# A change to a kernel

A Trainium2 kernel in Tile for eight cores. Each change is traced through the code before it is run; then its result is given, and at the end why.

## The inputs

From the reference program:

~~~python
kernel_name = 'mk_conv_preact_d1_conv_nhwc256_173335'
~~~

The reference program's inputs, by name, type and shape, before any split over the cores:

~~~text
x: bfloat16 [4, 64, 256, 256]
L0_conv_kw1: bfloat16 [1, 1, 8, 8, 2]
L0_conv_kw2: bfloat16 [1, 1, 8, 8, 2]
L0_conv_qw1: bfloat16 [1, 1, 8, 8, 2]
L0_conv_qw2: bfloat16 [1, 1, 8, 8, 2]
L0_conv_vw1: bfloat16 [1, 1, 8, 8, 2]
L0_conv_vw2: bfloat16 [1, 1, 8, 8, 2]
L0_conv_mix_w1: bfloat16 [1, 1, 32, 32, 2]
L0_conv_mix_w2: bfloat16 [1, 1, 32, 32, 2]
L0_conv_mix_bias: bfloat16 [1]
L0_conv_mix_skip_w: bfloat16 [1, 1]
L0_conv_mix_skip_b: bfloat16 [1]
L0_conv_mix_norm_w: bfloat16 [1]
L0_conv_mix_norm_b: bfloat16 [1]
L0_conv_norm1_w: bfloat16 [1]
L0_conv_norm1_b: bfloat16 [1]
L0_conv_an_w: bfloat16 [1]
L0_conv_an_b: bfloat16 [1]
L0_conv_norm2_w: bfloat16 [1]
L0_conv_norm2_b: bfloat16 [1]
L0_conv_mon_w: bfloat16 [1]
L0_conv_mon_b: bfloat16 [1]
~~~

## The kernel

This version passes the check below. Parts that the changes do not touch are left out, as marked.

~~~python
import numpy as np
import ml_dtypes
from concourse import bass, mybir
from concourse.libnrt import PhysicalAddress, get_dma_mask_from_physical, logical_to_physical_core_id
BF = mybir.dt.bfloat16
F32 = mybir.dt.float32
ACT = mybir.ActivationFunctionType
OP = mybir.AluOpType
AX = mybir.AxisListType
GROUPS = [list(range(8))]
EPS = 1e-5
PIECES = 2
def input_shard_spec():
    return {"x": (None, ("core_a", "core_b", "hbm"), None, None)}
def _constants():
    t = 2 * np.pi / 256
    p = np.arange(128)
    out = {}
    d = np.zeros((128, 2, 65))
    k = np.arange(1, 33)
    for s in range(2):
        a = t * np.outer(2 * p + s, k)
# ... lines 23 to 26 left out
    for wh in range(2):
        a = t * np.outer(128 * wh + p, ky)
        C, S = np.cos(a), np.sin(a)
# ... lines 30 to 57 left out
    pm = np.zeros((32, 3, 33))
    for i in range(32):
        pm[i, 0, i] = 1
# ... lines 61 to 63 left out
    mk = np.zeros((128, 512 + 99))
# ... lines 65 to 83 left out
def kernel(tc, ins, outs):
    nc = tc.nc
    V, S, G, T = nc.vector, nc.scalar, nc.gpsimd, nc.tensor
# ... lines 87 to 93 left out
    with ExitStack() as es:
        pool = es.enter_context(tc.sbuf_pool(name="one", bufs=1))
        wk = es.enter_context(tc.sbuf_pool(name="wk", bufs=2))
        pbig = es.enter_context(tc.psum_pool(name="pbig", bufs=3))
        psm = es.enter_context(tc.psum_pool(name="psm", bufs=2))
        pgp = es.enter_context(tc.psum_pool(name="pgp", bufs=1))
        pfin = es.enter_context(tc.psum_pool(name="pfin", bufs=2))
        cb = pool.tile([128, flat.shape[1]], BF, name="cb")
        cf = pool.tile([128, 256], F32, name="cf")
        o = offs
        nc.scalar.dma_start(out=cb[:, o["dft"] : o["cab"]], in_=cst_d[:, o["dft"] : o["cab"]])
        xt = [pool.tile([128, 8, 512], BF, name=f"x{b}") for b in range(4)]
        def load(b, j, n):
            nc.sync.dma_start(out=xt[b][:, j : j + n], in_=x[b, j : j + n].rearrange("c (p s) w -> p c (s w)", s=2))
        for j in range(4):
# ... lines 109 to 112 left out
        load(1, 0, 8)
        nc.sync.dma_start(out=cb[:, o["cab"] : o["mk"]], in_=cst_d[:, o["cab"] : o["mk"]])
        names = ["norm1_w", "an_w", "norm2_w", "mon_w", "mix_norm_w", "mix_skip_w", "an_b", "mon_b"]
        scr = pool.tile([1, 8], BF, name="scr")
        for j, n in enumerate(names):
            ap = g(n)
            ap = ap[:, :] if len(ap.shape) == 2 else ap[:].unsqueeze(0)
            nc.gpsimd.dma_start(out=scr[0:1, j : j + 1], in_=ap)
        raw8 = pool.tile([8, 6, 16], BF, name="raw8")
        raw32 = pool.tile([32, 2, 64], BF, name="raw32")
        for j, n in enumerate(["qw1", "qw2", "kw1", "kw2", "vw1", "vw2"]):
            nc.gpsimd.dma_start(out=raw8[:, j], in_=g(n)[0, 0].rearrange("i y c -> i (y c)"))
        for j, n in enumerate(["mix_w1", "mix_w2"]):
            nc.gpsimd.dma_start(out=raw32[:, j], in_=g(n)[0, 0].rearrange("i y c -> i (y c)"))
        dft = cb[:, o["dft"] : o["cab"]].rearrange("p (s k) -> p s k", s=2)
        cab = cb[:, o["cab"] : o["iw"]].rearrange("p (w a v m) -> p w a v m", w=2, a=2, v=2)
        iwc = cb[:, o["iw"] : o["ih"]]
        ih = cb[:, o["ih"] : o["idb"]].rearrange("p (s h) -> p s h", s=2)
        idb = cb[:, o["idb"] : o["mk"]]
        mk = cb[:32, o["mk"] : o["mk"] + 512].rearrange("p (a s c y) -> p a s c y", a=4, s=2, c=2)
        pm = cb[:32, o["mk"] + 512 : o["i8"]].rearrange("p (a k) -> p a k", a=3)
        id8 = cb[:, o["i8"] :].rearrange("p (v m) -> p v m", v=2)
        idf, bones = cf[:, 0:128], cf[:, 128:256]
        onf = pool.tile([128, 128], F32, name="onf")
        hof = pool.tile([128, 128], F32, name="hof")
        onb = pool.tile([128, 128], BF, name="onb")
        epst = pool.tile([128, 2], F32, name="epst")
# ... lines 140 to 143 left out
        V.memset(onf[:], 1.0)
        V.memset(hof[:], 0.5)
        NB = 2
        xz = pool.tile([64, 2, 36, 32], BF, name="xz")
        ft = [pool.tile([128, 8, 64], BF, name=f"ft{i}") for i in range(NB)]
        iws = [pool.tile([128, 512], BF, name=f"iw{i}") for i in range(NB)]
        for t in (xz, *ft):
            V.memset(t[:], 0.0)
        def rsqrt(o_, i_, bias=True, scale=1.0):
            S.activation(out=o_, in_=i_, func=ACT.Ln, scale=scale, **({"bias": epst[: o_.shape[0], bias - 1 : bias]} if bias else {}))
            S.activation(out=o_, in_=o_, func=ACT.Exp, scale=-0.5)
        near = pool.tile([128, 3, 4096], BF, name="near")
        far = [pool.tile([128, 4, 4096], BF, name=f"far{i}") for i in range(2)]
        def slot(b, r):
            return near[:, r - 1] if r < 4 else far[b % 2][:, r - 4]
        ex = {}
        ybs = {}
        def phase_a(b):
            e = ex[b] = wk.tile([128, 9, 160], F32, name="ex", bufs=4)
            yb = ybs[b] = wk.tile([128, 16, 64], BF, name="yb", bufs=4)
            mine = e[:, 0].bitcast(BF).rearrange("p (u f) -> p u f", u=16)[:, :, 0:16].rearrange("p u (c k) -> p u c k", c=2)
            mineq = e[:, 0].rearrange("p (u f) -> p u f", u=16)[:, :, 8:10]
            sqs, pys = {}, {}
            def square(i):
                sq = sqs[i] = wk.tile([128, 2, 512], BF, tag="sq", name="sq", bufs=2)
                src = xt[b][:, 2 * i : 2 * i + 2]
                if i % 2 == 0:
                    S.activation(out=sq[:], in_=src, func=ACT.Square)
                else:
                    V.tensor_tensor(out=sq[:], in0=src, in1=src, op=OP.mult)
            def cols(u, s):
                c = s * 256 + (u % 2) * 128
                return slice(c, c + 128)
            square(0)
            for i in range(4):
                if i < 3:
                    square(i + 1)
                ps = pbig.tile([128, 512], F32, tag="big", name="ps_y")
                py = ps[:, 0:264].rearrange("p (u k) -> p u k", u=4)
                for u in range(4):
                    for s in range(2):
                        T.matmul(py[:, u, 0:65], lhsT=xt[b][:, 2 * i + u // 2, cols(u, s)], rhs=dft[:, s], start=s == 0, stop=s == 1)
                yield
                for u in range(4):
                    for s in range(2):
                        T.matmul(py[:, u, 65:66], lhsT=sqs[i][:, u // 2, cols(u, s)], rhs=onb[:, 0:1], start=s == 0, stop=s == 1)
                us = slice(4 * i, 4 * i + 4)
                V.tensor_copy(out=mine[:, us], in_=py[:, :, 0:64].rearrange("p u (c k) -> p u c k", c=2)[:, :, :, 0:8])
                V.tensor_copy(out=mineq[:, us], in_=py[:, :, 64:66])
                S.copy(out=yb[:, us], in_=py[:, :, 0:64])
                if i == 3:
                    with tc.collective(replica_groups=GROUPS, shared_outs=[e[:, 1:9]], sems=64 if b == 0 else 1) as cc:
                        inc = cc.remote_dma_broadcast_einops(e[:, 1:9], e[:, 0], remote_sem=cc.sems[0], repeat="R p f -> S p R f")
                        cc.wait_inc(cc.sems[0], inc, acquire=[e[:, 1:9]])
                yield
        def prepare():
            scf = pool.tile([1, 8], F32, name="scf")
            V.tensor_copy(out=scf[:], in_=scr[:])
            ps = psm.tile([128, 512], F32, tag="sm", name="ps_sc")
            T.matmul(ps[:, 0:8], lhsT=onf[0:1, :], rhs=scf[:], start=True, stop=True)
            sc = pool.tile([128, 24], F32, name="sc")
            V.tensor_copy(out=sc[:, 0:8], in_=ps[:, 0:8])
            n1w, anw, n2w, monw, mnw, sw, anb, monb = [sc[:, j : j + 1] for j in range(8)]
            sw2, bsum, k1, k2, k3, swk1, nswk1, nn, t = [sc[:, j : j + 1] for j in range(8, 17)]
            tt = lambda o_, a, b_, op=OP.mult: V.tensor_tensor(out=o_, in0=a, in1=b_, op=op)
            ts = lambda o_, a, c, op=OP.mult: V.tensor_scalar(out=o_, in0=a, scalar1=c, scalar2=None, op0=op)
            tt(bsum, anb, monb, OP.add)
            tt(k1, mnw, monw)
            tt(k1, k1, n2w)
            tt(t, mnw, mnw)
# ... lines 214 to 218 left out
            tt(k3, t, k2)
            ts(k3, k3, EPS * EPS, OP.add)
            tt(swk1, sw, k1)
            ts(nswk1, swk1, -1.0 / 256)
            tt(nn, n1w, n1w)
            ts(nn, nn, 131072.0)
            psw = psm.tile([128, 512], F32, tag="sm", name="ps_w")
            col = 0
            wcol = {}
            for j, n in enumerate(["q", "k", "v", "m"]):
                m, L = (8, 8) if n != "m" else (32, 32)
                src = raw8[:, 2 * j : 2 * j + 2] if n != "m" else raw32[:]
                src = src.rearrange("i a (y c) -> i a y c", c=2)
                w4 = wk.tile([m, 4, 2, 2, 32], BF, tag="pw", name=f"tt_{n}", bufs=2)
                if L < 32:
                    V.memset(w4[:], 0.0)
                for a in range(4):
                    r = src[:, a % 2, :, a // 2].unsqueeze(1).unsqueeze(1).to_broadcast([m, 2, 2, L])
                    V.tensor_tensor(out=w4[:, a, :, :, 0:L], in0=r, in1=mk[:m, a, :, :, 0:L], op=OP.mult)
                for a in range(2):
                    K = m + 1
                    wcol[n, a] = col
                    top, bot = [w4[:, 2 * a + i].rearrange("i s c y -> i (s c y)") for i in range(2)]
                    T.matmul(psw[:, col : col + K], lhsT=top, rhs=pm[:m, 0, 0:K], start=True, stop=False)
                    T.matmul(psw[:, col : col + K], lhsT=bot, rhs=pm[:m, 1 if n == "m" else 2, 0:K], start=False, stop=True)
                    col += K
            wt = pool.tile([128, col], F32, name="wt")
            V.tensor_copy(out=wt[:], in_=psw[:, 0:col])
            W = {key: wt[:, c0 : c0 + (33 if key[0] == "m" else 9)] for key, c0 in wcol.items()}
            ut = pool.tile([128, 2, 9], F32, name="ut")
            ut2 = pool.tile([128, 2, 9], F32, name="ut2")
            for a, (l, r, l2, r2, op) in enumerate([(("q", 0), ("k", 0), ("q", 1), ("k", 1), OP.add), (("q", 1), ("k", 0), ("q", 0), ("k", 1), OP.subtract)]):
                V.tensor_tensor(out=ut[:, a], in0=W[l], in1=W[r], op=OP.mult)
                V.tensor_tensor(out=ut2[:, a], in0=W[l2], in1=W[r2], op=OP.mult)
                V.tensor_tensor(out=ut[:, a], in0=ut[:, a], in1=ut2[:, a], op=op)
            V.tensor_scalar(out=ut[:], in0=ut[:], scalar1=nn, scalar2=None, op0=OP.mult)
            wv = pool.tile([128, 2, 2, 9], F32, name="wv")
            mp = pool.tile([128, 3, 9], F32, name="mp")
            V.tensor_scalar(out=wv[:, 0].rearrange("p v k -> p (v k)"), in0=wt[:, wcol["v", 0] : wcol["v", 0] + 18], scalar1=n1w, scalar2=None, op0=OP.mult)
            V.tensor_scalar(out=mp[:, 0], in0=W["m", 0][:, 0:9], scalar1=sw, scalar2=None, op0=OP.add)
            m1 = W["m", 1][:, 0:9]
# ... lines 260 to 263 left out
            wk2 = pool.tile([128, 9, 2, 32], BF, name="wk2")
            dg = wk.tile([128, 2, 9, 32], BF, tag="pw", name="dg", bufs=2)
# ... lines 266 to 274 left out
            for t in iws:
                V.tensor_copy(out=t[:], in_=iwc)
            wm = wt[:, wcol["m", 0] : wcol["m", 0] + 66].rearrange("p (v k) -> p v k", v=2)
            return dict(anw=anw, sw=sw, sw2=sw2, bsum=bsum, k1=k1, k2=k2, k3=k3, swk1=swk1, nswk1=nswk1, ut=ut, wk2=wk2, wm=wm)
        def small(shape, name, dt=F32, bufs=1, **kw):
            return wk.tile(shape, dt, name=name, bufs=bufs, **kw)
        syn = {}
        def phase_b(b, P):
# ... lines 283 to 289 left out
            ps = psm.tile([128, 512], F32, tag="sm", name="ps_g")
# ... lines 291 to 300 left out
            V.tensor_scalar(out=nv, in0=nv, scalar1=0.0, scalar2=None, op0=OP.min)
            rsqrt(r, nv, scale=-1.0)
            sx = small([128, 2, 2, 72], "sx", bufs=1)
            tq = small([128, 2, 72], "tq", bufs=1)
            a0 = small([128, 2, 72], "a0", BF, bufs=1)
            V.tensor_scalar(out=nm, in0=m, scalar1=-1.0, scalar2=None, op0=OP.mult)
            mw = lambda w: mq[:, w, 0:1]
            for w in range(2):
# ... lines 309 to 314 left out
            V.tensor_scalar(out=cr[:, 0].rearrange("p a v m -> p (a v m)"), in0=cab[:, 0].rearrange("p a v m -> p (a v m)"), scalar1=rw(0), scalar2=None, op0=OP.mult)
            V.tensor_scalar(out=cr[:, 1, :, 1], in0=cab[:, 1, :, 1], scalar1=rw(1), scalar2=None, op0=OP.mult)
            V.tensor_tensor(out=r2, in0=r, in1=r, op=OP.mult)
            V.tensor_tensor(out=mr, in0=m, in1=r, op=OP.mult)
            for w in range(2):
                V.tensor_scalar(out=sx[:, w, 0], in0=sqv[:, :, w, 0], scalar1=mw(w), scalar2=None, op0=OP.subtract)
                V.scalar_tensor_tensor(out=sx[:, w, 1], in0=tq[:, w], scalar=nm[:, w : w + 1], in1=sqv[:, :, w, 1], op0=OP.mult, op1=OP.add)
            yv = en.bitcast(BF).rearrange("p n (w f) -> p n w f", w=2)[:, :, :, 0:16].rearrange("p n w (c k) -> p n w c k", c=2)
            pxl = pbig.tile([128, 512], F32, tag="big", name="ps_xl")
            xl = pxl[:, 0:144].rearrange("p (v i k) -> p v i k", v=2, k=9)
# ... lines 325 to 332 left out
            pst = psm.tile([128, 512], F32, tag="sm", name="ps_st")
            for q, rr in enumerate([r, r2]):
                for w in range(2):
                    T.matmul(pst[:, 72 * q : 72 * q + 72], lhsT=rr[:, w : w + 1].to_broadcast([128, 128]), rhs=sx[:, w, q], start=w == 0, stop=w == 1)
            xm = small([128, 64, 8], "xm", BF)
            x0 = small([128, 64], "x0", BF)
            pxm = []
            for hf in range(2):
                px = pbig.tile([128, 512], F32, tag="big", name="ps_xm")
# ... lines 342 to 355 left out
            V.tensor_tensor(out=pp[:], in0=xl, in1=P["ut"][:].unsqueeze(2).to_broadcast([128, 2, 8, 9]), op=OP.mult)
# ... lines 357 to 359 left out
            vs = small([128, 3, 72], "vs")
            musq, vx, rs = [vs[:, j] for j in range(3)]
            S.activation(out=musq, in_=pst[:, 0:72], func=ACT.Square, scale=1.0 / 256)
            V.scalar_tensor_tensor(out=vx, in0=pst[:, 72:144], scalar=1.0 / 256, in1=musq, op0=OP.mult, op1=OP.subtract)
            V.tensor_scalar(out=vx, in0=vx, scalar1=0.0, scalar2=None, op0=OP.max)
            S.copy(out=xm[:, 0:32].rearrange("p n k -> p (n k)"), in_=pxm[0][:, 0:256])
# ... lines 366 to 370 left out
            pxh = pbig.tile([128, 512], F32, tag="big", name="ps_xh")
            xh = pxh[:, 0:384].rearrange("p (v i k) -> p v i k", v=2, k=24)
            yo = yb[:].rearrange("p (i w) (c k) -> p i w c k", w=2, c=2)
            def high(v):
                n = 0
                for w in range(2):
                    for a in range(2):
                        T.matmul(xh[:, v], lhsT=cr[:, w, a, v], rhs=yo[:, :, w, a, 8:32], start=n == 0, stop=n == 3)
                        n += 1
            high(0)
            pgr = psm.tile([128, 512], F32, tag="sm", name="ps_gr")
            for k in range(9):
                T.matmul(pgr[0:8, 0:64], lhsT=pq[:, :, k], rhs=x0[:] if k == 0 else xm[:, :, k - 1], start=k == 0, stop=k == 8)
            prt = psm.tile([128, 512], F32, tag="sm", name="ps_rt")
            T.matmul(prt[0:64, 0:1], lhsT=rs[0:1, 8:72], rhs=onf[0:1, 0:1], start=True, stop=True)
            T.matmul(prt[0:64, 1:2], lhsT=rs[0:1, 0:64], rhs=onf[0:1, 0:1], start=True, stop=True)
            yield
            rst = small([64, 2], "rst")
            V.tensor_copy(out=rst[:], in_=prt[0:64, 0:2])
            pxt = pbig.tile([128, 512], F32, tag="big", name="ps_xt")
            T.matmul(prt[0:64, 64:128], lhsT=x0[:], rhs=P["wk2"][:, 0].rearrange("p a m -> p (a m)"), start=True, stop=True)
            pxt4 = pxt[0:64, 0:512].rearrange("p (a k m) -> p a k m", a=2, k=8)
            for k in range(8):
                T.matmul(pxt4[:, :, k], lhsT=xm[:, :, k], rhs=P["wk2"][:, k + 1], start=True, stop=True)
            lg = small([8, 64], "lg")
            nmx = small([8, 1], "nmx")
            V.tensor_tensor_reduce(out=lg[:], in0=pgr[0:8, 0:64], in1=rs[0:8, 8:72], scale=rst[0:8, 1:2], scalar=-3.0e38, op0=OP.mult, op1=OP.max, accum_out=nmx[:])
            V.tensor_scalar(out=nmx[:], in0=nmx[:], scalar1=-1.0, scalar2=None, op0=OP.mult)
            eb = small([8, 64], "eb", BF)
            S.activation(out=eb[:], in_=lg[:], func=ACT.Exp, bias=nmx[:])
            pdt = psm.tile([128, 512], F32, tag="sm", name="ps_dt")
            T.matmul(pdt[0:64, 0:8], lhsT=eb[:], rhs=idb[0:8, 0:8], start=True, stop=True)
            high(1)
            q8y = lambda ap: ap.rearrange("p (q y) -> p q y", y=8)
            S.activation(out=xz[:, 0, 4:36, 0:8], in_=q8y(pxt[0:64, 0:256]), func=ACT.Copy, scale=rst[:, 0:1])
            V.tensor_scalar(out=xz[:, 1, 4:36, 0:8], in0=q8y(pxt[0:64, 256:512]), scalar1=rst[:, 0:1], scalar2=None, op0=OP.mult)
            V.tensor_scalar(
                out=xz[:, :, 0:4, 0:8], in0=prt[0:64, 64:128].rearrange("p (a q y) -> p a q y", a=2, y=8), scalar1=rst[:, 0:1], scalar2=None, op0=OP.mult
            )
            dt = small([64, 8], "dt", BF)
            V.tensor_copy(out=dt[:], in_=pdt[0:64, 0:8])
            yield
            pxd = psm.tile([128, 512], F32, tag="sm", name="ps_xd")
            xd = pxd[:, 0:144].rearrange("p (v i k) -> p v i k", v=2, k=9)
            for v in range(2):
                for k in range(9):
                    T.matmul(xd[:, v, :, k], lhsT=xz[:, v, 4 * k : 4 * k + 4].rearrange("p q y -> p (q y)"), rhs=dt[:], start=True, stop=True)
            T.matmul(pxd[:, 144:152], lhsT=onb[0:64, 1:2].to_broadcast([64, 128]), rhs=dt[:], start=True, stop=True)
            S.copy(out=xos[:, :, :, 9:33], in_=xh)
            mt = wk.tile([128, 2, 8, 33], F32, tag="pw", name="mt", bufs=2)
            mx = small([128, 8, 33], "mx")
            n2 = mt[:, 0]
            xn = small([128, 2, 8, 9], "xn")
            V.tensor_tensor(out=mt[:], in0=xos[:], in1=P["wm"].unsqueeze(2).to_broadcast([128, 2, 8, 33]), op=OP.mult)
            V.tensor_tensor(out=mx[:], in0=mt[:, 0], in1=mt[:, 1], op=OP.add)
            V.tensor_copy(out=xn[:, 0], in_=xos[:, 0, :, 0:9])
            V.scalar_tensor_tensor(out=xn[:, 1], in0=xos[:, 0, :, 0:9], scalar=P["sw"], in1=mx[:, :, 0:9], op0=OP.mult, op1=OP.add)
            pr = small([128, 4, 8, 9], "pr")
            S.activation(out=pr[:, 0:2], in_=xd, func=ACT.Square)
            V.scalar_tensor_tensor(out=n2, in0=xos[:, 0], scalar=P["sw2"], in1=mx[:], op0=OP.mult, op1=OP.add)
            V.tensor_tensor(out=n2, in0=n2, in1=mx[:], op=OP.mult)
            V.tensor_tensor(out=pr[:, 2:4], in0=xd, in1=xn[:], op=OP.mult)
            sums = small([128, 5, 8], "sums")
            V.tensor_reduce(out=sums[:, 4], in_=n2, axis=AX.X, op=OP.add)
            V.tensor_reduce(out=sums[:, 0:4].rearrange("p a i -> p (a i)"), in_=pr[:].rearrange("p a i k -> p (a i) k"), axis=AX.X, op=OP.add)
            q8 = small([128, 16, 8], "q8", bufs=2)
            es, u0, al, alk, ua, ub, va, cv, t, u, gg, A, nA = [q8[:, j] for j in range(13)]
            S.activation(out=es, in_=pxd[:, 144:152], func=ACT.Square, scale=EPS**0.5)
            pss = psm.tile([128, 512], F32, tag="sm", name="ps_ss")
            sv = pss[:, 0:40].rearrange("p (a i) -> p a i", i=8)
            T.matmul(pss[:, 0:40], lhsT=hof[:], rhs=sums[:].rearrange("p a i -> p (a i)"), start=True, stop=True)
            yield
            V.tensor_tensor(out=t, in0=sv[:, 0], in1=es, op=OP.add)
            rsqrt(al, t, bias=0)
            V.tensor_scalar(out=q8[:, 6:8], in0=sv[:, 0:3:2], scalar1=EPS * EPS, scalar2=None, op0=OP.mult)
            V.tensor_scalar(out=u0, in0=vx[:, 0:8], scalar1=P["k3"], scalar2=None, op0=OP.mult)
            V.scalar_tensor_tensor(out=q8[:, 4:6], in0=sv[:, 1:4:2], scalar=P["k2"], in1=q8[:, 6:8], op0=OP.mult, op1=OP.add)
            V.scalar_tensor_tensor(out=u0, in0=sv[:, 4], scalar=P["k2"], in1=u0, op0=OP.mult, op1=OP.add)
            mxk = small([128, 8, 33], "mxk")
            V.tensor_scalar(out=mxk[:], in0=mx[:], scalar1=P["k1"], scalar2=None, op0=OP.mult)
            prr = pbig.tile([128, 512], F32, tag="big", name="ps_rr")
# ... lines 452 to 458 left out
            syn[b] = (rb, A, {})
            yield
            V.tensor_scalar(out=al, in0=al, scalar1=P["anw"], scalar2=None, op0=OP.mult)
            V.tensor_tensor(out=u, in0=ua, in1=al, op=OP.mult)
            V.scalar_tensor_tensor(out=u, in0=ub, scalar=2.0, in1=u, op0=OP.mult, op1=OP.add)
            V.tensor_tensor(out=u, in0=u, in1=al, op=OP.mult)
            V.tensor_tensor(out=u, in0=u, in1=u0, op=OP.add)
            rsqrt(gg, u, bias=2)
            V.tensor_scalar(out=alk, in0=al, scalar1=P["k1"], scalar2=None, op0=OP.mult)
            ee = small([128, 2, 8, 9], "ee")
            V.tensor_tensor(out=ee[:], in0=xd, in1=q8[:, 2:4].unsqueeze(3).to_broadcast([128, 2, 8, 9]), op=OP.mult)
            V.tensor_tensor(out=mxk[:, :, 0:9], in0=mxk[:, :, 0:9], in1=ee[:, 1], op=OP.add)
            V.tensor_copy(out=mxk[0:1, :, 0], in_=muk[:])
            V.tensor_copy(out=ee[0:1, 0, :, 0], in_=P["bsum"][0:1].to_broadcast([1, 8]))
# ... lines 473 to 476 left out
            V.tensor_scalar(out=A, in0=gg, scalar1=P["swk1"], scalar2=1.0, op0=OP.mult, op1=OP.add)
# ... lines 478 to 483 left out
        def scaled(b, j):
            rb, A, xrs = syn[b]
            if j in xrs:
                return
            xr = xrs[j] = wk.tile([128, 2, 512], BF, name="xr", bufs=2)
            V.tensor_tensor(
                out=xr[:].rearrange("p i (s w) -> p (i s) w", s=2),
                in0=xt[b][:, 2 * j : 2 * j + 2].rearrange("p i (s w) -> p (i s) w", s=2),
                in1=rb[:].unsqueeze(1).to_broadcast([128, 4, 256]),
                op=OP.mult,
            )
        def phase_o(b):
            rb, A, xrs = syn[b]
            nb = b % NB
            fb, iw = ft[nb], iws[nb][:].rearrange("p (c w) -> p c w", c=2)
            gss = {}
            def rows(j):
                gs = gss[j] = small([128, 2, 256], "gs", BF, bufs=2)
                pG = pgp.tile([128, 512], F32, tag="G", name="ps_G")
                for i in range(2):
                    img = 2 * j + i
                    ws = slice(256 * i, 256 * i + 256)
                    T.matmul(pG[64:128, ws], lhsT=fb[:, img], rhs=iw[:, 1], start=True, stop=True)
                    T.matmul(pG[0:64, ws], lhsT=fb[:, img], rhs=iw[:, 0], start=True, stop=True)
                S.copy(out=gs[:].rearrange("p i w -> p (i w)"), in_=pG[:])
            def image(img):
                j, i = img // 2, img % 2
                scaled(b, j)
                pf = pfin.tile([128, 512], F32, tag="fin", name="ps_f")
                T.matmul(pf[:], lhsT=idb, rhs=xt[b][:, img], start=True, stop=False)
                for s in range(2):
                    T.matmul(pf[:, 256 * s : 256 * s + 256], lhsT=ih[:, s], rhs=gss[j][:, i], start=False, stop=s == 1)
                V.scalar_tensor_tensor(out=xt[b][:, img], in0=xrs[j][:, i], scalar=A[:, img : img + 1], in1=pf[:], op0=OP.mult, op1=OP.add)
            rows(0)
            for img in range(8):
                image(img)
                if img % 2 == 0 and img < 6:
                    rows(img // 2 + 1)
                yield
        def phase_s(b):
            NP = 4 if b == 0 else 2
            n = 8 // NP
            bufs = [near[:], far[b % 2][:]]
            with tc.collective(
                replica_groups=GROUPS, shared_outs=bufs, sems=7 * NP, alternate_barrier_sems=True, stream=f"send{b % 2}"
            ) as cc:
                for pc in range(NP):
                    fs = slice(pc * n * 512, (pc + 1) * n * 512)
                    for arm in tc.SwitchCoreId([mybir.EngineType.Pool], n=512):
                        me = arm.logical % 8
                        base = arm.logical - me
                        phys = [logical_to_physical_core_id(base + k, arm.node_id_4) for k in range(8)]
                        masks = [get_dma_mask_from_physical(phys[k], phys[0]) for k in range(8)]
                        if me:
                            pa = PhysicalAddress.from_phys(phys[0], node_id=arm.node_id_4)
                            cc.remote_dma(
                                slot(b, me)[:, fs],
                                xt[b][:, pc * n : (pc + 1) * n].rearrange("p i f -> p (i f)"),
                                remote_sem=cc.sems[7 * pc + me - 1],
                                pid=pa.pnc,
                                routing_id=pa.rid,
                                dma_engine_mask=masks[me],
                            )
                        else:
                            if pc == 0:
                                cc.wait_entry_barrier(synchronizes=bufs)
                            for k in range(1, 8):
                                cc.wait_inc(cc.sems[7 * pc + k - 1], masks[k].bit_count(), acquire=[slot(b, k)[:, fs]])
            with tc.If(pid == 0):
                for rs_ in ([0, 1, 2, 3], [4, 5, 6, 7]):
                    for pc in range(NP):
                        for r in rs_:
                            fs = slice(pc * n * 512, (pc + 1) * n * 512)
                            src = xt[b][:, pc * n : (pc + 1) * n] if r == 0 else slot(b, r)[:, fs].rearrange("p (i f) -> p i f", f=512)
                            c0 = r * 8 + pc * n
                            nc.sync.dma_start(out=out[b, c0 : c0 + n].rearrange("c (p s) w -> p c (s w)", s=2), in_=src)
        def run(steps):
            for _ in steps:
                pass
        def chain(*gs):
            for g_ in gs:
                yield from g_
        def weave(main, filler, plan):
            for i, _ in enumerate(main):
                for _ in range(plan[i] if i < len(plan) else 0):
                    next(filler, None)
        E_ = mybir.EngineType
        with tc.manual_schedule(engines={E_.PE, E_.DVE, E_.Activation}):
            run(phase_a(0))
            P = prepare()
            run(phase_a(1))
            for b in range(2, 4):
                V.tensor_copy(out=xt[b][0:1, 0, 0:1], in_=ex[1][0:1, 0, 149:150])
                load(b, 0, 8)
            later = chain(phase_a(2), phase_a(3))
            weave(phase_b(0, P), later, [0, 0, 0, 0, 0, 0, 0, 0, 0])
            for b in range(4):
                o_steps = phase_o(b)
                if b < 3:
                    if b == 0:
                        filler = o_steps
                        for _ in range(2):
                            next(filler)
                    weave(phase_b(b + 1, P), o_steps, [1, 1, 1, 1, 1, 1, 1, 1, 1])
                run(o_steps)
                if b == 0:
                    run(later)
                phase_s(b)
~~~

## The check

Each version is built for the chip and then run in the instruction-level simulator with its race detector on. The run must end, and the outputs must be finite and agree with the reference within bounds. A version can fail by a data race, a semaphore race, a deadlock, NaN or inf, wrong values, a read of memory that it has not written, or a refusal by the build. The simulator fills memory that was never written with NaN and refuses most reads of bytes that still belong to an earlier tile. Tile gives a tile its slot at its first write; tiles of one tag take their slots in the order in which the code first writes them, while other ready work may be reordered; a deadlock over slots is found when the kernel is built.

## Change 1, to the kernel above

~~~diff
--- before.py
+++ after.py
@@ -112,18 +112,18 @@
         nc.sync.dma_start(out=cf[:], in_=f32_d[:, :])
         load(1, 0, 8)
         nc.sync.dma_start(out=cb[:, o["cab"] : o["mk"]], in_=cst_d[:, o["cab"] : o["mk"]])
-        names = ["norm1_w", "an_w", "norm2_w", "mon_w", "mix_norm_w", "mix_skip_w", "an_b", "mon_b"]
-        scr = pool.tile([1, 8], BF, name="scr")
-        for j, n in enumerate(names):
-            ap = g(n)
-            ap = ap[:, :] if len(ap.shape) == 2 else ap[:].unsqueeze(0)
-            nc.gpsimd.dma_start(out=scr[0:1, j : j + 1], in_=ap)
         raw8 = pool.tile([8, 6, 16], BF, name="raw8")
         raw32 = pool.tile([32, 2, 64], BF, name="raw32")
         for j, n in enumerate(["qw1", "qw2", "kw1", "kw2", "vw1", "vw2"]):
             nc.gpsimd.dma_start(out=raw8[:, j], in_=g(n)[0, 0].rearrange("i y c -> i (y c)"))
         for j, n in enumerate(["mix_w1", "mix_w2"]):
             nc.gpsimd.dma_start(out=raw32[:, j], in_=g(n)[0, 0].rearrange("i y c -> i (y c)"))
+        names = ["norm1_w", "an_w", "norm2_w", "mon_w", "mix_norm_w", "mix_skip_w", "an_b", "mon_b"]
+        scr = pool.tile([1, 8], BF, name="scr")
+        for j, n in enumerate(names):
+            ap = g(n)
+            ap = ap[:, :] if len(ap.shape) == 2 else ap[:].unsqueeze(0)
+            nc.sync.dma_start(out=scr[0:1, j : j + 1], in_=ap)
         dft = cb[:, o["dft"] : o["cab"]].rearrange("p (s k) -> p s k", s=2)
         cab = cb[:, o["cab"] : o["iw"]].rearrange("p (w a v m) -> p w a v m", w=2, a=2, v=2)
         iwc = cb[:, o["iw"] : o["ih"]]
@@ -144,10 +144,10 @@
         V.memset(onf[:], 1.0)
         V.memset(hof[:], 0.5)
         NB = 2
-        xz = pool.tile([64, 2, 36, 32], BF, name="xz")
+        xz = [pool.tile([64, 36, 32], BF, name=f"xz{i}") for i in range(2)]
         ft = [pool.tile([128, 8, 64], BF, name=f"ft{i}") for i in range(NB)]
         iws = [pool.tile([128, 512], BF, name=f"iw{i}") for i in range(NB)]
-        for t in (xz, *ft):
+        for t in (*xz, *ft):
             V.memset(t[:], 0.0)
         def rsqrt(o_, i_, bias=True, scale=1.0):
             S.activation(out=o_, in_=i_, func=ACT.Ln, scale=scale, **({"bias": epst[: o_.shape[0], bias - 1 : bias]} if bias else {}))
@@ -196,17 +196,37 @@
                         inc = cc.remote_dma_broadcast_einops(e[:, 1:9], e[:, 0], remote_sem=cc.sems[0], repeat="R p f -> S p R f")
                         cc.wait_inc(cc.sems[0], inc, acquire=[e[:, 1:9]])
                 yield
-        def prepare():
+        def prepare(P):
+            psw = psm.tile([128, 512], F32, tag="sm", name="ps_w")
+            col = 0
+            wcol = {}
+            for j, n in enumerate(["q", "k", "v", "m"]):
+                m, L = (8, 8) if n != "m" else (32, 32)
+                src = raw8[:, 2 * j : 2 * j + 2] if n != "m" else raw32[:]
+                src = src.rearrange("i a (y c) -> i a y c", c=2)
+                w4 = wk.tile([m, 4, 2, 2, 32], BF, tag="pw", name=f"tt_{n}", bufs=2)
+                if L < 32:
+                    G.memset(w4[:], 0.0)
+                for a in range(4):
+                    r = src[:, a % 2, :, a // 2].unsqueeze(1).unsqueeze(1).to_broadcast([m, 2, 2, L])
+                    G.tensor_tensor(out=w4[:, a, :, :, 0:L], in0=r, in1=mk[:m, a, :, :, 0:L], op=OP.mult)
+                for a in range(2):
+                    K = m + 1
+                    wcol[n, a] = col
+                    top, bot = [w4[:, 2 * a + i].rearrange("i s c y -> i (s c y)") for i in range(2)]
+                    T.matmul(psw[:, col : col + K], lhsT=top, rhs=pm[:m, 0, 0:K], start=True, stop=False)
+                    T.matmul(psw[:, col : col + K], lhsT=bot, rhs=pm[:m, 1 if n == "m" else 2, 0:K], start=False, stop=True)
+                    col += K
             scf = pool.tile([1, 8], F32, name="scf")
-            V.tensor_copy(out=scf[:], in_=scr[:])
+            G.tensor_copy(out=scf[:], in_=scr[:])
             ps = psm.tile([128, 512], F32, tag="sm", name="ps_sc")
             T.matmul(ps[:, 0:8], lhsT=onf[0:1, :], rhs=scf[:], start=True, stop=True)
-            sc = pool.tile([128, 24], F32, name="sc")
+            sc = pool.tile([128, 32], F32, name="sc")
             V.tensor_copy(out=sc[:, 0:8], in_=ps[:, 0:8])
             n1w, anw, n2w, monw, mnw, sw, anb, monb = [sc[:, j : j + 1] for j in range(8)]
-            sw2, bsum, k1, k2, k3, swk1, nswk1, nn, t = [sc[:, j : j + 1] for j in range(8, 17)]
-            tt = lambda o_, a, b_, op=OP.mult: V.tensor_tensor(out=o_, in0=a, in1=b_, op=op)
-            ts = lambda o_, a, c, op=OP.mult: V.tensor_scalar(out=o_, in0=a, scalar1=c, scalar2=None, op0=op)
+            sw2, bsum, k1, k2, k3, swk1, nswk1, nn, t, k2a, ea, k2b, eb_, k1a, an2 = [sc[:, j : j + 1] for j in range(8, 23)]
+            tt = lambda o_, a, b_, op=OP.mult: G.tensor_tensor(out=o_, in0=a, in1=b_, op=op)
+            ts = lambda o_, a, c, op=OP.mult: G.tensor_scalar(out=o_, in0=a, scalar1=c, scalar2=None, op0=op)
             tt(bsum, anb, monb, OP.add)
             tt(k1, mnw, monw)
             tt(k1, k1, n2w)
@@ -219,29 +239,17 @@
             tt(k3, t, k2)
             ts(k3, k3, EPS * EPS, OP.add)
             tt(swk1, sw, k1)
-            ts(nswk1, swk1, -1.0 / 256)
+            ts(nswk1, swk1, -1.0 / 65536)
             tt(nn, n1w, n1w)
+            tt(an2, anw, anw)
+            tt(k2a, k2, an2)
+            ts(ea, an2, EPS * EPS)
+            tt(k2b, k2, anw)
+            ts(k2b, k2b, 2.0)
+            ts(eb_, anw, 2.0 * EPS * EPS)
+            tt(k1a, k1, anw)
             ts(nn, nn, 131072.0)
-            psw = psm.tile([128, 512], F32, tag="sm", name="ps_w")
-            col = 0
-            wcol = {}
-            for j, n in enumerate(["q", "k", "v", "m"]):
-                m, L = (8, 8) if n != "m" else (32, 32)
-                src = raw8[:, 2 * j : 2 * j + 2] if n != "m" else raw32[:]
-                src = src.rearrange("i a (y c) -> i a y c", c=2)
-                w4 = wk.tile([m, 4, 2, 2, 32], BF, tag="pw", name=f"tt_{n}", bufs=2)
-                if L < 32:
-                    V.memset(w4[:], 0.0)
-                for a in range(4):
-                    r = src[:, a % 2, :, a // 2].unsqueeze(1).unsqueeze(1).to_broadcast([m, 2, 2, L])
-                    V.tensor_tensor(out=w4[:, a, :, :, 0:L], in0=r, in1=mk[:m, a, :, :, 0:L], op=OP.mult)
-                for a in range(2):
-                    K = m + 1
-                    wcol[n, a] = col
-                    top, bot = [w4[:, 2 * a + i].rearrange("i s c y -> i (s c y)") for i in range(2)]
-                    T.matmul(psw[:, col : col + K], lhsT=top, rhs=pm[:m, 0, 0:K], start=True, stop=False)
-                    T.matmul(psw[:, col : col + K], lhsT=bot, rhs=pm[:m, 1 if n == "m" else 2, 0:K], start=False, stop=True)
-                    col += K
+            yield
             wt = pool.tile([128, col], F32, name="wt")
             V.tensor_copy(out=wt[:], in_=psw[:, 0:col])
             W = {key: wt[:, c0 : c0 + (33 if key[0] == "m" else 9)] for key, c0 in wcol.items()}
@@ -252,6 +260,7 @@
                 V.tensor_tensor(out=ut2[:, a], in0=W[l2], in1=W[r2], op=OP.mult)
                 V.tensor_tensor(out=ut[:, a], in0=ut[:, a], in1=ut2[:, a], op=op)
             V.tensor_scalar(out=ut[:], in0=ut[:], scalar1=nn, scalar2=None, op0=OP.mult)
+            yield
             wv = pool.tile([128, 2, 2, 9], F32, name="wv")
             mp = pool.tile([128, 3, 9], F32, name="mp")
             V.tensor_scalar(out=wv[:, 0].rearrange("p v k -> p (v k)"), in0=wt[:, wcol["v", 0] : wcol["v", 0] + 18], scalar1=n1w, scalar2=None, op0=OP.mult)
@@ -261,6 +270,7 @@
                 V.tensor_tensor(out=mp[:, 1], in0=wv[:, 0, v], in1=mp[:, 0], op=OP.mult)
                 V.tensor_tensor(out=mp[:, 2], in0=wv[:, 0, 1 - v], in1=m1, op=OP.mult)
                 V.tensor_tensor(out=wv[:, 1, v], in0=mp[:, 1], in1=mp[:, 2], op=op)
+            yield
             wk2 = pool.tile([128, 9, 2, 32], BF, name="wk2")
             dg = wk.tile([128, 2, 9, 32], BF, tag="pw", name="dg", bufs=2)
             for st in range(2):
@@ -273,9 +283,10 @@
                     )
                 V.tensor_tensor(out=wk2[:, :, st], in0=dg[:, 0], in1=dg[:, 1], op=OP.add)
             for t in iws:
-                V.tensor_copy(out=t[:], in_=iwc)
+                G.tensor_copy(out=t[:], in_=iwc)
             wm = wt[:, wcol["m", 0] : wcol["m", 0] + 66].rearrange("p (v k) -> p v k", v=2)
-            return dict(anw=anw, sw=sw, sw2=sw2, bsum=bsum, k1=k1, k2=k2, k3=k3, swk1=swk1, nswk1=nswk1, ut=ut, wk2=wk2, wm=wm)
+            P.update(anw=anw, sw=sw, sw2=sw2, bsum=bsum, k1=k1, k2=k2, k3=k3, swk1=swk1, nswk1=nswk1, k2a=k2a, ea=ea, k2b=k2b, eb=eb_, k1a=k1a, ut=ut, wk2=wk2, wm=wm)
+            yield
         def small(shape, name, dt=F32, bufs=1, **kw):
             return wk.tile(shape, dt, name=name, bufs=bufs, **kw)
         syn = {}
@@ -300,11 +311,11 @@
                 V.scalar_tensor_tensor(out=nv[:, w : w + 1], in0=mq[:, w, 0:1], scalar=mq[:, w, 0:1], in1=mq[:, w, 1:2], op0=OP.mult, op1=OP.subtract)
             V.tensor_scalar(out=nv, in0=nv, scalar1=0.0, scalar2=None, op0=OP.min)
             rsqrt(r, nv, scale=-1.0)
-            sx = small([128, 2, 2, 72], "sx", bufs=1)
-            tq = small([128, 2, 72], "tq", bufs=1)
-            a0 = small([128, 2, 72], "a0", BF, bufs=1)
+            sx = small([128, 2, 72], "sx", BF)
+            tq = small([128, 2, 72], "tq")
+            a0 = small([128, 2, 72], "a0", BF)
+            mw = lambda w: mq[:, w, 0:1]
             V.tensor_scalar(out=nm, in0=m, scalar1=-1.0, scalar2=None, op0=OP.mult)
-            mw = lambda w: mq[:, w, 0:1]
             for w in range(2):
                 V.tensor_scalar(out=a0[:, w], in0=sqv[:, :, w, 0], scalar1=mw(w), scalar2=256.0, op0=OP.subtract, op1=OP.mult)
             for w in range(2):
@@ -314,11 +325,12 @@
             S.activation(out=cr[:, 1, :, 0], in_=cab[:, 1, :, 0], func=ACT.Copy, scale=rw(1))
             V.tensor_scalar(out=cr[:, 0].rearrange("p a v m -> p (a v m)"), in0=cab[:, 0].rearrange("p a v m -> p (a v m)"), scalar1=rw(0), scalar2=None, op0=OP.mult)
             V.tensor_scalar(out=cr[:, 1, :, 1], in0=cab[:, 1, :, 1], scalar1=rw(1), scalar2=None, op0=OP.mult)
-            V.tensor_tensor(out=r2, in0=r, in1=r, op=OP.mult)
+            rbf = small([128, 2, 2], "rbf", BF)
+            V.tensor_copy(out=rbf[:, 0], in_=r)
             V.tensor_tensor(out=mr, in0=m, in1=r, op=OP.mult)
+            V.tensor_tensor(out=rbf[:, 1], in0=r, in1=r, op=OP.mult)
             for w in range(2):
-                V.tensor_scalar(out=sx[:, w, 0], in0=sqv[:, :, w, 0], scalar1=mw(w), scalar2=None, op0=OP.subtract)
-                V.scalar_tensor_tensor(out=sx[:, w, 1], in0=tq[:, w], scalar=nm[:, w : w + 1], in1=sqv[:, :, w, 1], op0=OP.mult, op1=OP.add)
+                V.scalar_tensor_tensor(out=sx[:, w], in0=tq[:, w], scalar=nm[:, w : w + 1], in1=sqv[:, :, w, 1], op0=OP.mult, op1=OP.add)
             yv = en.bitcast(BF).rearrange("p n (w f) -> p n w f", w=2)[:, :, :, 0:16].rearrange("p n w (c k) -> p n w c k", c=2)
             pxl = pbig.tile([128, 512], F32, tag="big", name="ps_xl")
             xl = pxl[:, 0:144].rearrange("p (v i k) -> p v i k", v=2, k=9)
@@ -331,9 +343,9 @@
                 for w in range(2):
                     T.matmul(xl[:, v, :, 0:1], lhsT=cr[:, w, 0, v], rhs=a0[:, w, 0:8].unsqueeze(2), start=w == 0, stop=w == 1)
             pst = psm.tile([128, 512], F32, tag="sm", name="ps_st")
-            for q, rr in enumerate([r, r2]):
+            for q, src in enumerate([a0, sx]):
                 for w in range(2):
-                    T.matmul(pst[:, 72 * q : 72 * q + 72], lhsT=rr[:, w : w + 1].to_broadcast([128, 128]), rhs=sx[:, w, q], start=w == 0, stop=w == 1)
+                    T.matmul(pst[:, 72 * q : 72 * q + 72], lhsT=rbf[:, q, w : w + 1].to_broadcast([128, 128]), rhs=src[:, w], start=w == 0, stop=w == 1)
             xm = small([128, 64, 8], "xm", BF)
             x0 = small([128, 64], "x0", BF)
             pxm = []
@@ -359,7 +371,7 @@
             S.copy(out=xos[:, :, :, 0:9], in_=xl)
             vs = small([128, 3, 72], "vs")
             musq, vx, rs = [vs[:, j] for j in range(3)]
-            S.activation(out=musq, in_=pst[:, 0:72], func=ACT.Square, scale=1.0 / 256)
+            S.activation(out=musq, in_=pst[:, 0:72], func=ACT.Square, scale=1.0 / 65536)
             V.scalar_tensor_tensor(out=vx, in0=pst[:, 72:144], scalar=1.0 / 256, in1=musq, op0=OP.mult, op1=OP.subtract)
             V.tensor_scalar(out=vx, in0=vx, scalar1=0.0, scalar2=None, op0=OP.max)
             S.copy(out=xm[:, 0:32].rearrange("p n k -> p (n k)"), in_=pxm[0][:, 0:256])
@@ -378,74 +390,79 @@
                         T.matmul(xh[:, v], lhsT=cr[:, w, a, v], rhs=yo[:, :, w, a, 8:32], start=n == 0, stop=n == 3)
                         n += 1
             high(0)
+            prt = psm.tile([128, 512], F32, tag="sm", name="ps_rt")
+            T.matmul(prt[0:64, 0:1], lhsT=rs[0:1, 8:72], rhs=onf[0:1, 0:1], start=True, stop=True)
+            T.matmul(prt[0:64, 1:2], lhsT=rs[0:1, 0:64], rhs=onf[0:1, 0:1], start=True, stop=True)
             pgr = psm.tile([128, 512], F32, tag="sm", name="ps_gr")
             for k in range(9):
                 T.matmul(pgr[0:8, 0:64], lhsT=pq[:, :, k], rhs=x0[:] if k == 0 else xm[:, :, k - 1], start=k == 0, stop=k == 8)
-            prt = psm.tile([128, 512], F32, tag="sm", name="ps_rt")
-            T.matmul(prt[0:64, 0:1], lhsT=rs[0:1, 8:72], rhs=onf[0:1, 0:1], start=True, stop=True)
-            T.matmul(prt[0:64, 1:2], lhsT=rs[0:1, 0:64], rhs=onf[0:1, 0:1], start=True, stop=True)
+            high(1)
+            wm = lambda ks: P["wm"][:, :, ks].unsqueeze(2).to_broadcast([128, 2, 8, ks.stop - ks.start])
+            mt = wk.tile([128, 2, 8, 33], F32, tag="pw", name="mt", bufs=2)
+            mx = small([128, 8, 33], "mx")
+            n2 = mt[:, 0]
+            xn = small([128, 2, 8, 9], "xn")
+            sums = small([128, 5, 8], "sums")
+            L, H = slice(0, 9), slice(9, 33)
+            V.tensor_tensor(out=mt[:, :, :, L], in0=xl, in1=wm(L), op=OP.mult)
+            V.tensor_tensor(out=mx[:, :, L], in0=mt[:, 0, :, L], in1=mt[:, 1, :, L], op=OP.add)
+            V.tensor_copy(out=xn[:, 0], in_=xos[:, 0, :, L])
+            V.scalar_tensor_tensor(out=xn[:, 1], in0=xos[:, 0, :, L], scalar=P["sw"], in1=mx[:, :, L], op0=OP.mult, op1=OP.add)
             yield
             rst = small([64, 2], "rst")
             V.tensor_copy(out=rst[:], in_=prt[0:64, 0:2])
-            pxt = pbig.tile([128, 512], F32, tag="big", name="ps_xt")
-            T.matmul(prt[0:64, 64:128], lhsT=x0[:], rhs=P["wk2"][:, 0].rearrange("p a m -> p (a m)"), start=True, stop=True)
-            pxt4 = pxt[0:64, 0:512].rearrange("p (a k m) -> p a k m", a=2, k=8)
-            for k in range(8):
-                T.matmul(pxt4[:, :, k], lhsT=xm[:, :, k], rhs=P["wk2"][:, k + 1], start=True, stop=True)
             lg = small([8, 64], "lg")
             nmx = small([8, 1], "nmx")
             V.tensor_tensor_reduce(out=lg[:], in0=pgr[0:8, 0:64], in1=rs[0:8, 8:72], scale=rst[0:8, 1:2], scalar=-3.0e38, op0=OP.mult, op1=OP.max, accum_out=nmx[:])
             V.tensor_scalar(out=nmx[:], in0=nmx[:], scalar1=-1.0, scalar2=None, op0=OP.mult)
             eb = small([8, 64], "eb", BF)
             S.activation(out=eb[:], in_=lg[:], func=ACT.Exp, bias=nmx[:])
+            pxt = pbig.tile([128, 512], F32, tag="big", name="ps_xt")
+            T.matmul(prt[0:64, 64:128], lhsT=x0[:], rhs=P["wk2"][:, 0].rearrange("p a m -> p (a m)"), start=True, stop=True)
+            pxt4 = pxt[0:64, 0:512].rearrange("p (a k m) -> p a k m", a=2, k=8)
+            for k in range(8):
+                T.matmul(pxt4[:, :, k], lhsT=xm[:, :, k], rhs=P["wk2"][:, k + 1], start=True, stop=True)
             pdt = psm.tile([128, 512], F32, tag="sm", name="ps_dt")
             T.matmul(pdt[0:64, 0:8], lhsT=eb[:], rhs=idb[0:8, 0:8], start=True, stop=True)
-            high(1)
             q8y = lambda ap: ap.rearrange("p (q y) -> p q y", y=8)
-            S.activation(out=xz[:, 0, 4:36, 0:8], in_=q8y(pxt[0:64, 0:256]), func=ACT.Copy, scale=rst[:, 0:1])
-            V.tensor_scalar(out=xz[:, 1, 4:36, 0:8], in0=q8y(pxt[0:64, 256:512]), scalar1=rst[:, 0:1], scalar2=None, op0=OP.mult)
-            V.tensor_scalar(
-                out=xz[:, :, 0:4, 0:8], in0=prt[0:64, 64:128].rearrange("p (a q y) -> p a q y", a=2, y=8), scalar1=rst[:, 0:1], scalar2=None, op0=OP.mult
-            )
+            S.activation(out=xz[0][:, 4:36, 0:8], in_=q8y(pxt[0:64, 0:256]), func=ACT.Copy, scale=rst[:, 0:1])
             dt = small([64, 8], "dt", BF)
+            for j in range(2):
+                V.tensor_scalar(out=xz[j][:, 0:4, 0:8], in0=q8y(prt[0:64, 64 + 32 * j : 96 + 32 * j]), scalar1=rst[:, 0:1], scalar2=None, op0=OP.mult)
             V.tensor_copy(out=dt[:], in_=pdt[0:64, 0:8])
+            V.tensor_scalar(out=xz[1][:, 4:36, 0:8], in0=q8y(pxt[0:64, 256:512]), scalar1=rst[:, 0:1], scalar2=None, op0=OP.mult)
             yield
             pxd = psm.tile([128, 512], F32, tag="sm", name="ps_xd")
             xd = pxd[:, 0:144].rearrange("p (v i k) -> p v i k", v=2, k=9)
             for v in range(2):
                 for k in range(9):
-                    T.matmul(xd[:, v, :, k], lhsT=xz[:, v, 4 * k : 4 * k + 4].rearrange("p q y -> p (q y)"), rhs=dt[:], start=True, stop=True)
+                    T.matmul(xd[:, v, :, k], lhsT=xz[v][:, 4 * k : 4 * k + 4].rearrange("p q y -> p (q y)"), rhs=dt[:], start=True, stop=True)
             T.matmul(pxd[:, 144:152], lhsT=onb[0:64, 1:2].to_broadcast([64, 128]), rhs=dt[:], start=True, stop=True)
-            S.copy(out=xos[:, :, :, 9:33], in_=xh)
-            mt = wk.tile([128, 2, 8, 33], F32, tag="pw", name="mt", bufs=2)
-            mx = small([128, 8, 33], "mx")
-            n2 = mt[:, 0]
-            xn = small([128, 2, 8, 9], "xn")
-            V.tensor_tensor(out=mt[:], in0=xos[:], in1=P["wm"].unsqueeze(2).to_broadcast([128, 2, 8, 33]), op=OP.mult)
-            V.tensor_tensor(out=mx[:], in0=mt[:, 0], in1=mt[:, 1], op=OP.add)
-            V.tensor_copy(out=xn[:, 0], in_=xos[:, 0, :, 0:9])
-            V.scalar_tensor_tensor(out=xn[:, 1], in0=xos[:, 0, :, 0:9], scalar=P["sw"], in1=mx[:, :, 0:9], op0=OP.mult, op1=OP.add)
+            S.copy(out=xos[:, :, :, H], in_=xh)
+            V.tensor_tensor(out=mt[:, :, :, H], in0=xos[:, :, :, H], in1=wm(H), op=OP.mult)
+            V.tensor_tensor(out=mx[:, :, H], in0=mt[:, 0, :, H], in1=mt[:, 1, :, H], op=OP.add)
             pr = small([128, 4, 8, 9], "pr")
             S.activation(out=pr[:, 0:2], in_=xd, func=ACT.Square)
-            V.scalar_tensor_tensor(out=n2, in0=xos[:, 0], scalar=P["sw2"], in1=mx[:], op0=OP.mult, op1=OP.add)
-            V.tensor_tensor(out=n2, in0=n2, in1=mx[:], op=OP.mult)
             V.tensor_tensor(out=pr[:, 2:4], in0=xd, in1=xn[:], op=OP.mult)
-            sums = small([128, 5, 8], "sums")
-            V.tensor_reduce(out=sums[:, 4], in_=n2, axis=AX.X, op=OP.add)
             V.tensor_reduce(out=sums[:, 0:4].rearrange("p a i -> p (a i)"), in_=pr[:].rearrange("p a i k -> p (a i) k"), axis=AX.X, op=OP.add)
             q8 = small([128, 16, 8], "q8", bufs=2)
             es, u0, al, alk, ua, ub, va, cv, t, u, gg, A, nA = [q8[:, j] for j in range(13)]
             S.activation(out=es, in_=pxd[:, 144:152], func=ACT.Square, scale=EPS**0.5)
             pss = psm.tile([128, 512], F32, tag="sm", name="ps_ss")
             sv = pss[:, 0:40].rearrange("p (a i) -> p a i", i=8)
-            T.matmul(pss[:, 0:40], lhsT=hof[:], rhs=sums[:].rearrange("p a i -> p (a i)"), start=True, stop=True)
+            T.matmul(pss[:, 0:32], lhsT=hof[:], rhs=sums[:, 0:4].rearrange("p a i -> p (a i)"), start=True, stop=True)
+            V.scalar_tensor_tensor(out=n2, in0=xos[:, 0], scalar=P["sw2"], in1=mx[:], op0=OP.mult, op1=OP.add)
             yield
             V.tensor_tensor(out=t, in0=sv[:, 0], in1=es, op=OP.add)
             rsqrt(al, t, bias=0)
-            V.tensor_scalar(out=q8[:, 6:8], in0=sv[:, 0:3:2], scalar1=EPS * EPS, scalar2=None, op0=OP.mult)
+            V.tensor_scalar(out=va, in0=sv[:, 0], scalar1=P["ea"], scalar2=None, op0=OP.mult)
+            V.tensor_scalar(out=cv, in0=sv[:, 2], scalar1=P["eb"], scalar2=None, op0=OP.mult)
+            V.scalar_tensor_tensor(out=ua, in0=sv[:, 1], scalar=P["k2a"], in1=va, op0=OP.mult, op1=OP.add)
+            V.scalar_tensor_tensor(out=ub, in0=sv[:, 3], scalar=P["k2b"], in1=cv, op0=OP.mult, op1=OP.add)
+            V.tensor_tensor(out=n2, in0=n2, in1=mx[:], op=OP.mult)
+            V.tensor_reduce(out=sums[:, 4], in_=n2, axis=AX.X, op=OP.add)
+            T.matmul(pss[:, 32:40], lhsT=hof[:], rhs=sums[:, 4], start=True, stop=True)
             V.tensor_scalar(out=u0, in0=vx[:, 0:8], scalar1=P["k3"], scalar2=None, op0=OP.mult)
-            V.scalar_tensor_tensor(out=q8[:, 4:6], in0=sv[:, 1:4:2], scalar=P["k2"], in1=q8[:, 6:8], op0=OP.mult, op1=OP.add)
-            V.scalar_tensor_tensor(out=u0, in0=sv[:, 4], scalar=P["k2"], in1=u0, op0=OP.mult, op1=OP.add)
             mxk = small([128, 8, 33], "mxk")
             V.tensor_scalar(out=mxk[:], in0=mx[:], scalar1=P["k1"], scalar2=None, op0=OP.mult)
             prr = pbig.tile([128, 512], F32, tag="big", name="ps_rr")
@@ -458,13 +475,14 @@
             S.copy(out=iw[64:65, 0], in_=prr[64:65, 256:512])
             syn[b] = (rb, A, {})
             yield
-            V.tensor_scalar(out=al, in0=al, scalar1=P["anw"], scalar2=None, op0=OP.mult)
             V.tensor_tensor(out=u, in0=ua, in1=al, op=OP.mult)
-            V.scalar_tensor_tensor(out=u, in0=ub, scalar=2.0, in1=u, op0=OP.mult, op1=OP.add)
+            V.tensor_tensor(out=u, in0=u, in1=ub, op=OP.add)
+            V.scalar_tensor_tensor(out=u0, in0=sv[:, 4], scalar=P["k2"], in1=u0, op0=OP.mult, op1=OP.add)
             V.tensor_tensor(out=u, in0=u, in1=al, op=OP.mult)
             V.tensor_tensor(out=u, in0=u, in1=u0, op=OP.add)
             rsqrt(gg, u, bias=2)
-            V.tensor_scalar(out=alk, in0=al, scalar1=P["k1"], scalar2=None, op0=OP.mult)
+            V.tensor_scalar(out=alk, in0=al, scalar1=P["k1a"], scalar2=None, op0=OP.mult)
+            V.tensor_scalar(out=al, in0=al, scalar1=P["anw"], scalar2=None, op0=OP.mult)
             ee = small([128, 2, 8, 9], "ee")
             V.tensor_tensor(out=ee[:], in0=xd, in1=q8[:, 2:4].unsqueeze(3).to_broadcast([128, 2, 8, 9]), op=OP.mult)
             V.tensor_tensor(out=mxk[:, :, 0:9], in0=mxk[:, :, 0:9], in1=ee[:, 1], op=OP.add)
@@ -517,8 +535,10 @@
             rows(0)
             for img in range(8):
                 image(img)
-                if img % 2 == 0 and img < 6:
+                if img % 2 == 1 and img < 6:
                     rows(img // 2 + 1)
+                if img == 7:
+                    phase_s(b)
                 yield
         def phase_s(b):
             NP = 4 if b == 0 else 2
@@ -569,23 +589,34 @@
                     next(filler, None)
         E_ = mybir.EngineType
         with tc.manual_schedule(engines={E_.PE, E_.DVE, E_.Activation}):
+            P = {}
             run(phase_a(0))
-            P = prepare()
+            prep = prepare(P)
+            next(prep)
             run(phase_a(1))
+            next(prep)
+            run(prep)
+            b0 = phase_b(0, P)
+            next(b0)
             for b in range(2, 4):
-                V.tensor_copy(out=xt[b][0:1, 0, 0:1], in_=ex[1][0:1, 0, 149:150])
+                V.tensor_copy(out=xt[b][0:1, 0, 0:1], in_=ex[0][0:1, 1, 149:150])
                 load(b, 0, 8)
-            later = chain(phase_a(2), phase_a(3))
-            weave(phase_b(0, P), later, [0, 0, 0, 0, 0, 0, 0, 0, 0])
-            for b in range(4):
-                o_steps = phase_o(b)
-                if b < 3:
-                    if b == 0:
-                        filler = o_steps
-                        for _ in range(2):
-                            next(filler)
-                    weave(phase_b(b + 1, P), o_steps, [1, 1, 1, 1, 1, 1, 1, 1, 1])
-                run(o_steps)
-                if b == 0:
-                    run(later)
-                phase_s(b)
+            run(b0)
+            o0 = phase_o(0)
+            next(o0)
+            next(o0)
+            o0 = chain(o0, phase_a(2))
+            weave(phase_b(1, P), o0, [1, 1, 1, 1, 2, 2, 2, 2, 2])
+            run(o0)
+            o1 = phase_o(1)
+            next(o1)
+            next(o1)
+            o1 = chain(o1, phase_a(3))
+            weave(phase_b(2, P), o1, [1, 1, 1, 1, 2, 2, 2, 2, 2])
+            run(o1)
+            o2 = phase_o(2)
+            next(o2)
+            next(o2)
+            weave(phase_b(3, P), o2, [1, 1, 1, 1, 1, 1, 1, 1, 1])
+            run(o2)
+            run(phase_o(3))
~~~

### Trace

1. Hunks, in order.
   - Loads: the eight `scr` loads move behind `raw8`/`raw32` and from `nc.gpsimd` to `nc.sync`.
   - `xz` becomes two [64,36,32] tiles.
   - `prepare(P)` becomes a generator. The `w4`/`psw` block moves first (tag `pw`, tag `sm`), much work goes to `G`, `sc` grows to 32 columns, and `k2a, ea, k2b, eb_, k1a, an2` are new.
   - `phase_b` statistics: `sx` and the new `rbf` are BF, `a0` feeds `pst`, and two constants become 1/65536.
   - `phase_b` middle: `prt` before `pgr`, `high(1)` earlier, `mt`/`mx` split into L and H, `pss` written by two matmuls, and the `u` algebra changed.
   - `phase_o`: `rows` after odd images, `phase_s(b)` at image 7.
   - Driver: new weave, and the gating copy reads `ex[0]`.

2. `scr` loads. HWDGE cannot cast, so is a cast needed? `x` goes into BF `xt` through `nc.sync`, so that input is bf16. `g` is left out, but `scr` is BF and only later widened into `scf`, which suits bf16 parameters. Reader `G.tensor_copy(out=scf[:], in_=scr[:])` waits on a dependence Tile tracks.

3. Operands on `G`. The Trainium skill says GpSimd cannot touch PSUM. `w4`, `raw8`, `mk`, `scf`, `sc`, `iws` and `iwc` are all SBUF. The two PSUM evacuations, `sc[:, 0:8]` from `ps` and `wt` from `psw`, stay on `V`. Shapes agree: `r` is [m,2,2,L] against `mk[:m, a, :, :, 0:L]`. Legal.

4. `sc` columns: `range(8, 23)` gives 15; the names from `sw2` to `an2` number 15. `k2` is already consumed by `tt(k3, t, k2)` before `k2a`, so it exists, though its line is in the left-out part of `prepare`. `P.update` passes `eb=eb_`, and the reads use `P["eb"]`, `P["ea"]`, `P["k2a"]`, `P["k2b"]`, `P["k1a"]`: all present. `run(prep)` exhausts the generator before `b0 = phase_b(0, P)`.

5. Slots in `prepare`. `pw` order is tt_q, tt_k, tt_v, tt_m, dg with two slots. tt_v on Pool waits for PE to read tt_q; those matmuls need only tt_q and `pm`. `sm`: ps_w and ps_sc occupy both slots across `phase_a(1)`, which uses only `big`. ps_g comes after both are copied out. Could Pool, holding the collective of `phase_a(0)`, block PE for ever? That wait needs the peers' `e[:, 0]`, whose writes in `phase_a(0)` need nothing of `prepare`. No cycle.

6. Statistics scaling. `a0` = 256·(value − mw), so `pst[:, 0:72]` is 256 times the former. `musq` was (p/256)²; now (256p/65536)², equal. `nswk1` drops by the same 256. Its reader, presumably `muk`, is left out. `pst[:, 72:144]` keeps its scale, with `rbf[:, 1]` holding r². bf16 rounding of `r` and `sx` is under 0.4% per element and is summed over 256 positions into fp32 PSUM. `rbf[:, 0]` and `rbf[:, 1]` are written before the `pst` matmuls. Values hold.

7. `sm` in `phase_b`: ps_g, ps_st, ps_rt, ps_gr, ps_dt, ps_xd, ps_ss. Does ps_dt wait on something behind it? If it takes ps_gr's slot, the reader is `tensor_tensor_reduce`, which needs `pgr`, `rs` and `rst`, all earlier. If it takes ps_rt's, the last reader is the `xz[j][:, 0:4, 0:8]` pair, which on `V` stands before `V.tensor_copy(out=dt[:], ...)`. Those reads need the `prt[0:64, 64:128]` matmul, which PE issues before `pdt`. Either way it drains.

8. `big` in `phase_b`: pxl, two pxm, pxh, pxt, prr over three slots. `xl` now has a late read, `V.tensor_tensor(out=mt[:, :, :, L], in0=xl, ...)`, placed after `high(1)` in the text. If pxh waited for pxl's slot, PE would wait on that `V` read; the printed `V` work ahead of it concerns `pp` and `vx`/`rs` (some lines left out) and depends on `xl` and `pst`, not on `high(0)`. No cycle shown. The operand is one PSUM and one SBUF input, shapes [128,2,8,9] and broadcast [128,2,8,9].

9. L/H split. L = 0:9 and H = 9:33 cover 33. `n2` needs all of `mx` and `xos[:, 0]`; both halves are written before it. `n2` aliases `mt[:, 0]`, whose last other readers, the two `mx` adds, come earlier on `V`. `xn` uses only L. Good.

10. `pss`. First matmul: columns 0:32 from `sums[:, 0:4]`; second: 32:40 from `sums[:, 4]`, `start=True` in the same bank. The Trainium skill says `first_mm` clears bits, not data, so columns 0:32 survive. Collision with the `V` reads of `sv[:, 0]` to `sv[:, 3]`? The second matmul waits for the `V` reduce into `sums[:, 4]`, queued after those reads. `sv[:, 4]` is read only after the yield. Clean.

11. Algebra. Old: with al' = al·anw, (ua·al' + 2ub)·al' + u0. New: ua carries anw², ub carries 2·anw, so (ua·al + ub)·al + u0 is the same. `alk` = al·k1·anw matches. `al` is multiplied by `anw` before `ee` reads `q8[:, 2:4]`.

12. `xz`: `4k : 4k+4` times 32 gives 128 lhsT columns; k=0 reads rows 0:4 from `prt`, k=8 reads 32:36 from `pxt`. Columns 8:32 keep the memset zero. Same layout per component.

13. `phase_o`. `rows(0)`; image 1 → rows(1); image 3 → rows(2); image 5 → rows(3); `gss[3]` precedes image 6. `gs` has two slots, `pG` one; each is read by earlier work. `phase_s` is defined before any call, and runs once for each of the four batches.

14. Driver. `phase_a(2)` is chained to o0 and finished by `run(o0)` before `phase_b(2)`; likewise `phase_a(3)` before `phase_b(3)`. The gate reads `ex[0][0:1, 1, 149:150]`: 149 is u=14, f=9, inside `mineq` (8:10) of rank 0, sent whole and acquired by `acquire=[e[:, 1:9]]`. The load overwrites the gate's element afterwards.

15. Weave against `big`. Plan [1,1,1,1,2,…]: images 2 to 5, then 6 and 7 at i=4, then `phase_a` two yields at a time, one whole ps_y per pair. A ps_y landing while pxl and both pxm are unread, with their readers later on ACT and `V`, would deadlock; at the four printed yields at most pxh remains pending. Some yields are in lines left out, so i=5 cannot be fixed exactly, but nine plan entries put it near the printed ones.

16. Collective order becomes a0, a1, s0, a2, s1, a3, s2, s3, identical on all cores. Core 0's Pool waits in s0 only for sends that peers issue before a2. `near` is still among the `shared_outs=bufs` of each `phase_s` collective. Semaphore counts per collective are unchanged; how they are recycled is not shown.

17. Weighing: no fault found in the printed lines. The riskiest new access is the second `pss` matmul into a bank that `V` reads, closed by `V.tensor_reduce(out=sums[:, 4], ...)` standing after those reads. What remains open is the interleaving of collectives and `big` slots. The forecast is a pass.

Verdict before the run: it passes the check (chance of passing: 77 in 100).

### Result

The version passed the check.

## Why change 1 passed

A near version read memory that it had not written, or went out of bounds:

~~~text
concourse.bass_interp.WorkerFailure: Worker process crashed during simulation: 1 (exit code 1), 2 (exit code 1), 3 (exit code 1), 4 (exit code 1), 5 (exit code 1), 6 (exit code 1), 7 (exit code 1), 8 (exit code 1)
Worker 1 raised RuntimeError: Attempt to read data for sbuf tensor st_472 (id: 55) accessed memory that's uninitialized
(The other workers' errors are in this exception's `raised`, and on stderr.)
~~~

From that version to this one:

~~~diff
--- before.py
+++ after.py
@@ -328,4 +328,5 @@
             rbf = small([128, 2, 2], "rbf", BF)
             V.tensor_copy(out=rbf[:, 0], in_=r)
+            V.tensor_tensor(out=mr, in0=m, in1=r, op=OP.mult)
             V.tensor_tensor(out=rbf[:, 1], in0=r, in1=r, op=OP.mult)
             for w in range(2):
~~~

The place that could most easily have broken is the rewrite of the statistics block in `phase_b`. The change deletes `V.tensor_tensor(out=r2, in0=r, in1=r, op=OP.mult)` and inserts `rbf` around the neighbouring line `V.tensor_tensor(out=mr, in0=m, in1=r, op=OP.mult)`. That `mr` line must survive, because it is the write that gives `mr` its bytes.

The near version lacks exactly this one line, and nothing else differs. Its run crashes on all eight workers, and worker 1's printed error is "Attempt to read data for sbuf tensor st_472 (id: 55) accessed memory that's uninitialized". The message names the tensor only as `st_472`. Likely it is the tile of which `mr` is a view, read by an instruction in a part left out; neither the view's declaration nor its reader is printed.

The deciding rule comes from the check and the message: most reads of bytes that no instruction has written are refused, as the one in the message was. In the passing version `mr` is computed on `V` after `r` and `m` exist, so its later reader finds written bytes. `r2` could go because its only printed reader, the old `for q, rr in enumerate([r, r2])`, went with it; `rbf[:, 1]` now holds r².

The trace in hindsight. The forecast was right, but no step tested `mr`; step 6 came nearest, checking only who writes `rbf[:, 0]` and `rbf[:, 1]`.

Step 16 is false in "Core 0's Pool waits in s0 only for sends": `cc.wait_inc` by default executes nothing and holds no engine; later accesses to the acquired `slot(b, k)` wait. Step 5's "Pool, holding the collective of `phase_a(0)`" worries about a hold of the same kind, which that wait does not make. Step 5 is also wrong that ps_sc occupies a slot across `phase_a(1)`: `V.tensor_copy(out=sc[:, 0:8], in_=ps[:, 0:8])` stands before the first `yield` of `prepare`, so only ps_w stays unread. Step 1 misplaces one of its two constants: `ts(nswk1, swk1, -1.0 / 65536)` is in `prepare`, not in `phase_b`.

Steps 6, 8 and 15 leaned on left-out lines: the reader of `nswk1`, the `vx`/`rs` work and the yields. The run settles for the checker the doubts on `big` slots, collective order and semaphore recycling; it settles nothing for a chip.

To carry over. When a change replaces neighbouring temporaries in a statistics block, list every name the old lines wrote, and for each confirm that either its write remains or all its readers are gone, readers in unprinted parts included.
